# A change to a kernel

A Trainium2 kernel in Tile for eight cores. Each change is traced through the code before it is run; then its result is given, and at the end why.

## The inputs

From the reference program:

~~~python
kernel_name = 'mk_adj_preln_d2_adj_r2_1636cf'
~~~

The reference program's inputs, by name, type and shape, before any split over the cores:

~~~text
x: bfloat16 [4096, 128]
adj: bfloat16 [4096, 4096]
L0_gnn_embed: bfloat16 [128, 128]
L0_gnn_layer: bfloat16 [256, 128]
L0_gnn_embed_bias: bfloat16 [128]
L0_gnn_layer_bias: bfloat16 [128]
L1_gnn_weight: bfloat16 [128, 128]
L1_gnn_bias: bfloat16 [128]
~~~

## The kernel

This version passes the check below. Parts that the changes do not touch are left out, as marked.

~~~python
import contextlib
import ml_dtypes
import numpy as np
import concourse.bass as bass
from concourse import mybir
F32 = mybir.dt.float32
BF16 = mybir.dt.bfloat16
U16 = mybir.dt.uint16
I32 = mybir.dt.int32
U32 = mybir.dt.uint32
AF = mybir.ActivationFunctionType
OP = mybir.AluOpType
AX = mybir.AxisListType
GROUPS = [list(range(8))]
LN_EPS = 1e-5
EPS = 1e-7
MAX_TANH = float(np.float32(1.0 - 1e-6))
MAX_TANH2 = float(np.float32(np.float64(np.float32(1.0 - 1e-6)) ** 2))
STEP = 640.0
BIG = 262144.0
SIGN = 32768.0
TINY = 1e-30
NEG_MIN = float(np.finfo(np.float32).min)
def input_shard_spec():
    c8 = ("core_a", "core_b", "hbm")
    return {"x": (c8, None), "adj": (c8, None)}
def bq(ap, n=128):
    return ap.unsqueeze(2).to_broadcast([128, 4, n])
def bf2(ap):
    return ap.unsqueeze(1).to_broadcast([128, 2, 4])
def bf(ap):
    return ap.unsqueeze(1).to_broadcast([128, 4, ap.shape[-1]])
def kernel(tc, ins, outs):
    nc = tc.nc
    V, S, G, T = nc.vector, nc.scalar, nc.gpsimd, nc.tensor
# ... lines 36 to 44 left out
    limit_np = np.tile(np.repeat([32, 128, 256, 384], 4), (128, 1))
    slot_np = (4 + p[:, None] // 32 == np.arange(8)[None, :]).astype(np.float32)
    const2_np = np.concatenate([digit_np, before_np, np.ones((128, 128)), limit_np, slot_np], axis=1)
    count_d = nc.inline_tensor(np.tile(np.arange(1, 385), (128, 1)).astype(np.uint16), name="const_count")
    const2_d = nc.inline_tensor(const2_np.astype(np.float32).astype(bf16), name="const_rank")
    tab = nc.dram_tensor("pool_table", [4097, 128], BF16)
    with contextlib.ExitStack() as st:
# ... lines 52 to 54 left out
        ps = st.enter_context(tc.psum_pool(name="ps", bufs=1))
        def sb(name, shape, dt=F32):
            return pool.tile(shape, dt, name=name)
# ... lines 58 to 61 left out
        ident, tri = cm[:, 0:128], cm[:, 128:256]
# ... lines 63 to 65 left out
        G.dma_start(out=b1[:], in_=ins["L0_gnn_embed_bias"][:].partition_broadcast(128))
        an = [pool.tile([128, 4, 512], BF16, tag=f"an{c}", name=f"an{c}") for c in range(8)]
# ... lines 68 to 70 left out
        wl = sb("wl", [128, 2, 128], BF16)
        G.dma_start(out=wl[:], in_=ins["L0_gnn_layer"][:, :].rearrange("(c k) f -> k c f", c=2))
        b2 = sb("b2", [128, 128], BF16)
        G.dma_start(out=b2[:], in_=ins["L0_gnn_layer_bias"][:].partition_broadcast(128))
# ... lines 75 to 77 left out
        digit, before, ones2 = cm2[:, 0:8], cm2[:, 8:136], cm2[:, 136:264]
        limit, slot = cm2[:, 264:280], cm2[:, 280:288]
        count = sb("count", [128, 384], U16)
        ones = sb("ones", [128, 1], BF16)
# ... lines 82 to 84 left out
        ex = sb("ex", [128, 4])
# ... lines 86 to 90 left out
        accw = sb("accw", [128, 1024], BF16)
        accd = sb("accd", [128, 512], BF16)
        at = sb("at", [128, 32, 512], BF16)
        w16 = sb("w16", [128, 32, 512], U16)
        uid = [0]
        def sc(shape=(128, 4)):
            uid[0] += 1
            return pool.tile(list(shape), F32, name=f"sc{uid[0]}")
        def tt(in0, in1, op, shape=(128, 4)):
            o = sc(shape)
            V.tensor_tensor(out=o[:], in0=in0, in1=in1, op=op)
            return o
        def ts(in0, s1, op0, s2=None, op1=None):
            o = sc()
            if op1 is None:
                V.tensor_scalar(out=o[:], in0=in0, scalar1=s1, scalar2=None, op0=op0)
            else:
                V.tensor_scalar(out=o[:], in0=in0, scalar1=s1, scalar2=s2, op0=op0, op1=op1)
            return o
        def stt(in0, s, in1, op0, op1):
            o = sc()
            V.scalar_tensor_tensor(out=o[:], in0=in0, scalar=s, in1=in1, op0=op0, op1=op1)
            return o
        def roots(s2):
            c = ts(s2, TINY, OP.max)
            ri = sc()
            G.tensor_tensor(out=ri[:], in0=c[:], in1=ex[:], op=OP.pow)
            return tt(c[:], ri[:], OP.mult)[:], ri[:]
        def lam(s2):
            lo = ts(s2, EPS * EPS, OP.max)
            cl = ts(s2, EPS * EPS, OP.max, MAX_TANH2, OP.min)
            rn = sc()
            G.tensor_tensor(out=rn[:], in0=lo[:], in1=ex[:], op=OP.pow)
            l2 = sc()
            S.activation(l2[:], cl[:], AF.Ln, bias=1.0, scale=-1.0)
            n = stt(rn[:], 1.0 / MAX_TANH, cl[:], OP.max, OP.mult)
            l1 = sc()
            S.activation(l1[:], n[:], AF.Ln, bias=1.0)
            t = stt(l2[:], -0.5, l1[:], OP.mult, OP.add)
            return t, rn[:]
        def mobius(nv, rgg, gb, y2, y2p):
            th = sc()
            S.activation(th[:], nv, AF.Tanh)
            s = tt(th[:], rgg, OP.mult)
            x2 = tt(th[:], th[:], OP.mult)
            a0 = stt(s[:], 2.0, gb, OP.mult, OP.mult)
            den = stt(x2[:], y2, a0[:], OP.mult, OP.add)
            be = ts(x2[:], -1.0, OP.mult, 1.0, OP.add)
            dc = ts(den[:], 1.0, OP.add, EPS, OP.max)
            a1 = ts(a0[:], y2p, OP.add)
            rd = sc()
            V.reciprocal(rd[:], dc[:])
            al = tt(s[:], a1[:], OP.mult)
            return al, be, rd, den, a1, x2
        def rowstats(src, mv, q):
            st6 = sc((128, 6))
            V.bn_stats(out=st6[:], in_=src)
            V.bn_aggr(out=mv[:, q], in_=st6[:])
        def rowstats4(srcs, mv):
            st6 = sc((128, 4, 6))
            for q in range(4):
                V.bn_stats(out=st6[:, q], in_=srcs[q])
            for q in range(4):
                V.bn_aggr(out=mv[:, q], in_=st6[:, q])
        def gather(tag, name, src, shape=[128, 8, 512]):
            dst = pool.tile(shape, BF16, tag=tag, name=name)
            with tc.collective(replica_groups=GROUPS, shared_outs=[dst[:]], sems=1) as cc:
                (recv,) = cc.sems
                inc = cc.remote_dma_broadcast_einops(dst[:], src[:], remote_sem=recv, repeat="R p f -> S p R f")
                cc.wait_inc(recv, inc, acquire=[dst[:]])
            return dst
        def bias_col(w, b, name):
            junk = pool.tile([128, 128], F32, tag="jk", name=name + "_j")
            col = sb(name + "_c", [128, 1])
            V.scalar_tensor_tensor(out=junk[:], in0=w, scalar=1.0, in1=b[:], op0=OP.mult, op1=OP.mult, accum_out=col[:])
            colb = sb(name + "_cb", [128, 1], BF16)
            V.tensor_copy(out=colb[:], in_=col[:])
            return colb
        def sumsq(b, name):
            junk = pool.tile([128, 128], F32, tag="jk", name=name + "_j")
            col = sb(name, [128, 1])
            V.scalar_tensor_tensor(out=junk[:], in0=b[:], scalar=1.0, in1=b[:], op0=OP.mult, op1=OP.mult, accum_out=col[:])
            colp = sb(name + "p", [128, 1])
            V.tensor_scalar(out=colp[:], in0=col[:], scalar1=1.0, scalar2=None, op0=OP.add)
            return col, colp
        def warm(func):
            junk = sc((128, 1))
            S.activation(junk[:], hot[:], func)
        def at_tr(n):
            r, u = divmod(n, 2)
            tag = "tp" if n % 5 in (0, 3) else "xr"
            tpa = ps.tile([128, 1024], BF16, tag=tag, bufs=2 if tag == "tp" else 3, name="tpa")
            for v in range(2):
                for q in range(4):
                    src = an[r][:, q].rearrange("p (k s) -> p s k", s=4)[:, 2 * u + v]
                    T.transpose(tpa[:, v * 512 + q * 128 : v * 512 + (q + 1) * 128], src, ident)
            return tpa
        def at_ev(n, tpa, eng):
            dst = at[:, 2 * n : 2 * n + 2].rearrange("p t i -> p (t i)")
            if eng == "a":
                S.copy(dst, tpa[:])
            else:
                V.tensor_copy(out=dst, in_=tpa[:])
        smc = ps.tile([128, 256], F32, tag="sm", bufs=1, name="smc")
        cnt = smc[:, 16:144].rearrange("p (q t) -> p q t", q=4)
        mks = {}
        def mask(r):
            mk = mkp.tile([128, 4, 512], BF16, name="mk")
            V.tensor_scalar(
                out=mk[:].rearrange("p t i -> p (t i)"),
                in0=at[:, 4 * r : 4 * r + 4].rearrange("p t i -> p (t i)"),
                scalar1=0.0, scalar2=None, op0=OP.not_equal,
            )
            mks[r] = mk
        xrs = {}
        def rank_mm(t):
            mk = mks[t // 4]
            xr = ps.tile([128, 512], F32, tag="xr", bufs=3, name="xr")
            T.matmul(xr[:], lhsT=tri, rhs=mk[:, t % 4], start=True, stop=True)
            for q in range(4):
                T.matmul(cnt[:, q, t : t + 1], lhsT=mk[:, t % 4, q * 128 : (q + 1) * 128], rhs=ones[:], start=True, stop=True)
            xrs[t] = xr
        def rank_ev(t, eng):
            xr = xrs.pop(t)
            if eng == "a":
                S.activation(w16[:, t], xr[:], AF.Relu, bias=nbig[:])
            else:
                V.tensor_scalar(out=w16[:, t], in0=xr[:], scalar1=BIG - SIGN, scalar2=0.0, op0=OP.subtract, op1=OP.max)
        m1 = {}
        def first_mask(r):
            m1[r] = pool.tile([128, 4, 512], BF16, tag=f"an{r}", name=f"m1_{r}")
            V.tensor_scalar(
                out=m1[r][:].rearrange("p t i -> p (t i)"),
                in0=w16[:, 4 * r : 4 * r + 4].rearrange("p t i -> p (t i)"),
                scalar1=SIGN, scalar2=None, op0=OP.is_equal,
            )
        cds_ps = []
        def codes(t):
            if not cds_ps:
                for k in range(2):
                    cds_ps.append(ps.tile([128, 2, 256], F32, tag="tp", bufs=2, name=f"cd{k}"))
            r, qj = divmod(t, 4)
            for q in range(4):
                dst = cds_ps[q // 2][:, q % 2].rearrange("p (r o s) -> p r o s", r=8, s=4)[:, r, :, qj]
                T.matmul(dst, lhsT=w16[:, t, q * 128 : (q + 1) * 128].bitcast(BF16), rhs=digit, start=True, stop=True)
        queue = list(range(32))
        order = []
        def fill_mm(k=1):
            for _ in range(k):
                if queue:
                    t = queue.pop(0)
                    rank_mm(t)
                    order.append(t)
        pending_codes = []
        def fill_ev(eng):
            if order:
                t = order.pop(0)
                rank_ev(t, eng)
                pending_codes.append(t)
        def fill_codes(keep=2):
            while len(pending_codes) > keep:
                codes(pending_codes.pop(0))
        PE, ACT, DVE = mybir.EngineType.PE, mybir.EngineType.Activation, mybir.EngineType.DVE
        with tc.manual_schedule(engines={PE, ACT, DVE}):
            warm(AF.Ln)
            h = sb("h", [128, 4, 128], BF16)
            sqj = sb("sqj", [128, 4, 128])
            mv, s2u, gg, rs, rs2 = sc((128, 4, 2)), sc(), sc(), sc(), sc()
            ta0 = at_tr(0)
            ta1 = at_tr(1)
# ... lines 261 to 265 left out
            G.tensor_tensor(out=rs[:], in0=vpe[:], in1=ex[:], op=OP.pow)
            tp = ps.tile([128, 512], BF16, tag="acc", bufs=1, name="tp")
            for q in range(4):
                T.transpose(tp[:, q * 128 : (q + 1) * 128], h[:, q], ident)
            hT = pool.tile([128, 512], BF16, tag="hT", name="hT")
            V.tensor_copy(out=hT[:], in_=tp[:])
            V.reciprocal(rs2[:], vpe[:])
            junk = ps.tile([128, 512], F32, tag="acc", bufs=1, name="junk")
            def keep_warm(k):
                for _ in range(k):
                    T.matmul(junk[:, 0:256], lhsT=ident, rhs=cm[:, 0:256], start=True, stop=True)
            g = ps.tile([128, 4, 128], F32, tag="w", bufs=1, name="g")
            for q in range(4):
                T.matmul(g[:, q], lhsT=hT[:, q * 128 : (q + 1) * 128], rhs=we[:], start=True, stop=True)
            s2h = tt(s2u[:], rs2[:], OP.mult)
# ... lines 281 to 284 left out
            for q in range(4):
# ... lines 286 to 321 left out
            keep_warm(8)
            def mob(th, rgg, gb, y2, y2p):
                s = tt(th[:], rgg[:], OP.mult)
                x2 = tt(th[:], th[:], OP.mult)
                a0 = stt(s[:], 2.0, gb[:], OP.mult, OP.mult)
                den = stt(x2[:], y2[:], a0[:], OP.mult, OP.add)
                be = ts(x2[:], -1.0, OP.mult, 1.0, OP.add)
                dc = ts(den[:], 1.0, OP.add, EPS, OP.max)
                a1 = ts(a0[:], y2p[:], OP.add)
                rd = sc()
                V.reciprocal(rd[:], dc[:])
                al = tt(s[:], a1[:], OP.mult)
                return al, be, rd, den, a1, x2
# ... lines 335 to 343 left out
            t1 = pool.tile([128, 4, 128], F32, tag="t1", name="t1")
            t2 = pool.tile([128, 4, 128], F32, tag="t2", name="t2")
# ... lines 346 to 357 left out
            v0 = pool.tile([128, 4, 128], BF16, tag="v0", name="v0")
            for q in range(4):
                if q % 2:
                    S.activation(v0[:, q], t1[:, q], AF.Copy, scale=rl[:, q : q + 1])
                else:
                    V.tensor_scalar(out=v0[:, q], in0=t1[:, q], scalar1=rl[:, q : q + 1], scalar2=None, op0=OP.mult)
            g0 = gather("ga", "g0", v0[:].rearrange("p q f -> p (q f)"))
            warm(AF.Tanh)
            tas = {3: ta3, 4: ta4, 5: ta5, 6: ta6, 7: ta7}
            for n in range(3, 16):
                at_ev(n, tas.pop(n), "a" if n % 5 in (1, 3) else "v")
                if n + 5 < 16:
                    tas[n + 5] = at_tr(n + 5)
# ... lines 371 to 375 left out
            l1b = bias_col(wl[:, 0], b2, "l1b")
            l2b = bias_col(wl[:, 1], b2, "l2b")
            y2, y2p = sumsq(b2, "y2")
            for r in range(8):
                mask(r)
            hq1 = sb("hq1", [128, 4, 128])
            ss1 = sc()
            mt = ps.tile([128, 512], F32, tag="acc", bufs=1, name="mt")
            for t in range(32):
                T.matmul(mt[:], lhsT=g0[:, t // 4, (t % 4) * 128 : (t % 4 + 1) * 128], rhs=at[:, t], start=(t == 0), stop=(t == 31))
                if t == 5:
                    for q in range(4):
                        T.matmul(smc[:, 4 + q : 5 + q], lhsT=hT[:, q * 128 : (q + 1) * 128], rhs=l1b[:], start=True, stop=True)
                    hq1p = ps.tile([128, 4, 128], F32, tag="w", bufs=1, name="hq1p")
# ... lines 390 to 393 left out
                    for q in range(4):
                        S.activation(sqj[:, q], hq1[:, q], AF.Square, accum_out=ss1[:, q : q + 1])
                if t >= 8 and t % 3 == 0:
# ... lines 397 to 399 left out
            mT = pool.tile([128, 512], BF16, tag="mT", name="mT")
            msq = pool.tile([128, 512], BF16, tag="msq", name="msq")
            S.activation(msq[:], mt[:], AF.Square)
            V.tensor_copy(out=mT[:], in_=mt[:])
            msb = ps.tile([128, 8], F32, tag="xr", bufs=3, name="msb")
            for q in range(4):
                T.matmul(msb[:, q : q + 1], lhsT=msq[:, q * 128 : (q + 1) * 128], rhs=ones[:], start=True, stop=True)
            mc = ts(msb[:, 0:4], TINY, OP.max)
            rm = sc()
            G.tensor_tensor(out=rm[:], in0=mc[:], in1=ex[:], op=OP.pow)
            mqp = ps.tile([128, 4, 128], F32, tag="w", bufs=1, name="mqp")
            for q in range(4):
                T.matmul(mqp[:, q], lhsT=mT[:, q * 128 : (q + 1) * 128], rhs=wl[:, 1], start=True, stop=True)
            for q in range(4):
                T.matmul(msb[:, 4 + q : 5 + q], lhsT=mT[:, q * 128 : (q + 1) * 128], rhs=l2b[:], start=True, stop=True)
            fill_mm(2)
            mq = sb("mq", [128, 4, 128])
            S.copy(mq[:], mqp[:])
            mm, cr = sc(), sc()
            for q in range(4):
                V.scalar_tensor_tensor(out=sqj[:, q], in0=mq[:, q], scalar=1.0, in1=hq1[:, q], op0=OP.mult, op1=OP.mult, accum_out=cr[:, q : q + 1])
                if q == 1:
                    rootm = tt(mc[:], rm[:], OP.mult)
            thm = sc()
            S.activation(thm[:], rootm[:], AF.Tanh)
            t1 = pool.tile([128, 4, 128], F32, tag="t1", name="t1b")
            t2 = pool.tile([128, 4, 128], F32, tag="t2", name="t2b")
            for q in (0, 1):
                S.activation(t1[:, q], mq[:, q], AF.Square, accum_out=mm[:, q : q + 1])
            for q in (2, 3):
                V.scalar_tensor_tensor(out=t1[:, q], in0=mq[:, q], scalar=1.0, in1=mq[:, q], op0=OP.mult, op1=OP.mult, accum_out=mm[:, q : q + 1])
                if q == 2:
                    th2 = tt(thm[:], thm[:], OP.mult)
                    ram = tt(thm[:], rm[:], OP.mult)
                    nc2 = tt(th2[:], s2h[:], OP.add)
            warm(AF.Ln)
            loc = ts(nc2[:], EPS * EPS, OP.max)
# ... lines 437 to 440 left out
            qv = sb("qv", [128, 4, 128])
            def make_qv(q):
                V.scalar_tensor_tensor(out=qv[:, q], in0=mq[:, q], scalar=ram[:, q : q + 1], in1=hq1[:, q], op0=OP.mult, op1=OP.add)
            u1 = tt(ram[:], mm[:], OP.mult)
            u2 = stt(cr[:], 2.0, u1[:], OP.mult, OP.add)
            u3 = tt(u2[:], ram[:], OP.mult)
            gg2 = tt(u3[:], ss1[:], OP.add)
# ... lines 448 to 450 left out
            gb2 = tt(msb[:, 4:8], ram[:], OP.mult)
            make_qv(0)
            ncl = stt(rnc[:], 1.0 / MAX_TANH, clc[:], OP.max, OP.mult)
            S.activation(l1c[:], ncl[:], AF.Ln, bias=1.0)
            warm(AF.Tanh)
            gb2 = tt(gb2[:], gl1[:], OP.add)
            kc = tt(rnc[:], ggq[:], OP.mult)
            make_qv(1)
# ... lines 459 to 463 left out
            make_qv(2)
            make_qv(3)
# ... lines 466 to 469 left out
            for k in range(7):
# ... lines 471 to 473 left out
            x1 = sb("x1", [128, 4, 128])
            h1 = pool.tile([128, 4, 128], BF16, tag="v0", name="h1")
# ... lines 476 to 486 left out
            for q in range(4):
                if q == 3:
                    S.activation(h1[:, q], t1[:, q], AF.Copy, scale=rs1[:, q : q + 1])
                else:
                    V.tensor_scalar(out=h1[:, q], in0=t1[:, q], scalar1=rs1[:, q : q + 1], scalar2=None, op0=OP.mult)
            g1 = gather("gb", "g1", h1[:].rearrange("p q f -> p (q f)"))
# ... lines 493 to 499 left out
            ut = ps.tile([128, 512], F32, tag="acc", bufs=1, name="ut")
            for t in range(32):
                T.matmul(ut[:], lhsT=g1[:, t // 4, (t % 4) * 128 : (t % 4 + 1) * 128], rhs=at[:, t], start=(t == 0), stop=(t == 31))
            cds = pool.tile([128, 4, 256], F32, tag="ga", name="cds")
# ... lines 504 to 507 left out
            some = sb("some", [128, 4, 32])
# ... lines 509 to 533 left out
            J = sb("J", [128, 4, 8])
# ... lines 535 to 547 left out
            first_mask(0)
            uT = pool.tile([128, 512], BF16, tag="mT", name="uT")
            pT = pool.tile([128, 512], BF16, tag="msq", name="pT")
            pr = [sb(f"pr{k}", [128, 256], BF16) for k in range(2)]
            prw = pool.tile([128, 512], BF16, tag="hT", name="prw")
            zps, pts = [], []
            for hf in range(2):
                hs = slice(hf * 256, (hf + 1) * 256)
                S.copy(uT[:, hs], ut[:, hs])
                zp = ps.tile([128, 256], F32, tag="w" if hf == 0 else "xr", bufs=1 if hf == 0 else 3, name="zp")
# ... lines 558 to 562 left out
            for hf in range(2):
                pt = ps.tile([128, 256], BF16, tag="xr", bufs=3, name="pt")
# ... lines 565 to 573 left out
            g2 = [pool.tile([128, 8, 256], BF16, tag=f"gs{k}", name=f"g2_{k}") for k in range(2)]
            with tc.collective(replica_groups=GROUPS, shared_outs=[g2[0][:], table, g2[1][:]], sems=3) as cc:
# ... lines 576 to 578 left out
                for dst, sem in ((g2[0][:], 0), (table, 1), (g2[1][:], 2)):
                    cc.wait_inc(cc.sems[sem], incs[sem], acquire=[dst])
            pos = smc[:, 144:160]
            indf = ind[:].rearrange("p c q -> p (c q)")
# ... lines 583 to 594 left out
            X = sb("X", [128, 4, 384], BF16)
# ... lines 596 to 602 left out
            XP = sb("XP", [128, 4, 4, 32], BF16)
# ... lines 604 to 615 left out
            idxc = sb("idxc", [128, 3, 8], I32)
# ... lines 617 to 625 left out
            V.tensor_tensor(out=mx1b[:], in0=mx1[:], in1=nok[:], op=OP.mult)
            def fetch(name, idx):
                dst = sb(name, [128, 128], BF16)
                G.indirect_dma_start(out=dst[:], out_offset=None, in_=tab[:, :], in_offset=bass.IndirectOffsetOnAxis(ap=idx, axis=0))
                return dst
            gp = fetch("gp", idxp[:])
            ga = [fetch(f"ga{k}", idxc[:, 0, k : k + 1]) for k in range(4)]
            gb = [fetch(f"gb{k}", idxc[:, 1, k : k + 1]) for k in range(2)]
            gd = fetch("gd", idxc[:, 2, 0:1])
            first_mask(1)
            first_mask(2)
            XT = sb("XT", [128, 3, 512], BF16)
            for e in range(3):
                xtp = ps.tile([128, 512], BF16, tag="xr", bufs=3, name="xtp")
# ... lines 640 to 642 left out
            mxt = ps.tile([1, 128], BF16, tag="acc", bufs=1, name="mxt")
# ... lines 644 to 646 left out
            V.memset(accw[:], 0.0)
            V.memset(accd[:], 0.0)
            for r in range(3, 8):
                first_mask(r)
            degb = ts(deg[:], 0.0, OP.is_equal, NEG_MIN, OP.mult)
            x1d = sb("x1d", [128, 4, 128])
            V.tensor_tensor(out=x1d[:], in0=x1[:], in1=bq(degb[:]), op=OP.add)
            def first_mm(t, tag, bufs):
                w = ps.tile([128, 512], F32, tag=tag, bufs=bufs, name="pw")
                r, q = divmod(t, 4)
                T.matmul(w[:], lhsT=g2[q // 2][:, r, (q % 2) * 128 : (q % 2 + 1) * 128], rhs=m1[r][:, q], start=True, stop=True)
                return w
            def direct(w):
                V.tensor_tensor(out=accd[:], in0=w[:], in1=accd[:], op=OP.max)
            tiles = [4 * r + q for half in range(2) for r in range(8) for q in (2 * half, 2 * half + 1)]
            for k in range(0, 32, 8):
                grp = tiles[k : k + 8]
                for j in range(3):
                    cp = rot.tile([128, 1024], BF16, tag="cp", name="cp")
# ... lines 666 to 671 left out
                if k == 16:
                    gpt = ps.tile([128, 128], BF16, tag="acc", bufs=1, name="gpt")
                    T.transpose(gpt[:], gp[:], ident)
                    gpm = sb("gpm", [128, 32], BF16)
                    V.tensor_reduce(out=gpm[:], in_=gpt[:].rearrange("f (s e) -> f e s", s=4), axis=AX.X, op=OP.max)
                    gpb = ps.tile([32, 128], BF16, tag="acc", bufs=1, name="gpb")
                    T.transpose(gpb[:], gpm[:], ident)
                    V.tensor_tensor(out=ga[0][:], in0=ga[0][:], in1=ga[1][:], op=OP.max)
                    V.tensor_tensor(out=ga[2][:], in0=ga[2][:], in1=ga[3][:], op=OP.max)
                    V.tensor_tensor(out=ga[0][0:32], in0=gpb[:], in1=ga[0][0:32], op=OP.max)
                    V.tensor_tensor(out=gb[0][:], in0=gb[0][:], in1=gb[1][:], op=OP.max)
                    V.tensor_tensor(out=ga[0][:], in0=ga[0][:], in1=ga[2][:], op=OP.max)
                    et = ps.tile([128, 512], F32, tag="w", bufs=1, name="et")
                    for e, src in enumerate((ga[0], gb[0], gd)):
                        T.matmul(et[:], lhsT=src[:], rhs=XT[:, e], start=(e == 0), stop=(e == 2))
            direct(et)
            V.tensor_tensor(out=accd[:], in0=accw[:, 0:512], in1=accd[:], op=OP.max)
# ... lines 689 to 691 left out
        with tc.For_i(1, nmax, 1):
            for t in range(32):
                mr = rot.tile([128, 512], BF16, tag="cp", name="mr")
                V.tensor_scalar(out=mr[:], in0=w16[:, t], scalar1=thr[:], scalar2=None, op0=OP.is_equal)
                w = ps.tile([128, 512], F32, tag="xr", bufs=3, name="pw2")
# ... lines 697 to 700 left out
        V.tensor_tensor(out=accd[:], in0=accw[:, 512:1024], in1=accd[:], op=OP.max)
        outr = out[:, :].rearrange("(r p q) f -> p r q f", r=8, q=4)
        ogs = []
        os_ = []
        for hf in range(2):
            fp = ps.tile([128, 2, 128], BF16, tag="tp", bufs=2, name="fp")
# ... lines 707 to 711 left out
            ogs.append(pool.tile([128, 8, 256], BF16, tag=("gb", "gs0")[hf], name=f"og{hf}"))
        with tc.collective(replica_groups=GROUPS, shared_outs=[ogs[0][:], ogs[1][:]], sems=2) as cc:
# ... lines 714 to 717 left out
            for k in range(2):
                cc.wait_inc(cc.sems[k], incs[k], acquire=[ogs[k][:]])
        for hf in range(2):
            nc.sync.dma_start(out=outr[:, :, 2 * hf : 2 * hf + 2], in_=ogs[hf][:].rearrange("p r (q f) -> p r q f", q=2))
~~~

## The check

Each version is built for the chip and then run in the instruction-level simulator with its race detector on. The run must end, and the outputs must be finite and agree with the reference within bounds. A version can fail by a data race, a semaphore race, a deadlock, NaN or inf, wrong values, a read of memory that it has not written, or a refusal by the build. The simulator fills memory that was never written with NaN and refuses most reads of bytes that still belong to an earlier tile. Tile gives a tile its slot at its first write; tiles of one tag take their slots in the order in which the code first writes them, while other ready work may be reordered; a deadlock over slots is found when the kernel is built.

## Change 1, to the kernel above

~~~diff
--- before.py
+++ after.py
@@ -90,6 +90,8 @@
         V.memset(zrow[:], 0.0)
         accw = sb("accw", [128, 1024], BF16)
         accd = sb("accd", [128, 512], BF16)
+        V.memset(accw[:], 0.0)
+        V.memset(accd[:], 0.0)
         at = sb("at", [128, 32, 512], BF16)
         w16 = sb("w16", [128, 32, 512], U16)
         uid = [0]
@@ -111,37 +113,6 @@
             o = sc()
             V.scalar_tensor_tensor(out=o[:], in0=in0, scalar=s, in1=in1, op0=op0, op1=op1)
             return o
-        def roots(s2):
-            c = ts(s2, TINY, OP.max)
-            ri = sc()
-            G.tensor_tensor(out=ri[:], in0=c[:], in1=ex[:], op=OP.pow)
-            return tt(c[:], ri[:], OP.mult)[:], ri[:]
-        def lam(s2):
-            lo = ts(s2, EPS * EPS, OP.max)
-            cl = ts(s2, EPS * EPS, OP.max, MAX_TANH2, OP.min)
-            rn = sc()
-            G.tensor_tensor(out=rn[:], in0=lo[:], in1=ex[:], op=OP.pow)
-            l2 = sc()
-            S.activation(l2[:], cl[:], AF.Ln, bias=1.0, scale=-1.0)
-            n = stt(rn[:], 1.0 / MAX_TANH, cl[:], OP.max, OP.mult)
-            l1 = sc()
-            S.activation(l1[:], n[:], AF.Ln, bias=1.0)
-            t = stt(l2[:], -0.5, l1[:], OP.mult, OP.add)
-            return t, rn[:]
-        def mobius(nv, rgg, gb, y2, y2p):
-            th = sc()
-            S.activation(th[:], nv, AF.Tanh)
-            s = tt(th[:], rgg, OP.mult)
-            x2 = tt(th[:], th[:], OP.mult)
-            a0 = stt(s[:], 2.0, gb, OP.mult, OP.mult)
-            den = stt(x2[:], y2, a0[:], OP.mult, OP.add)
-            be = ts(x2[:], -1.0, OP.mult, 1.0, OP.add)
-            dc = ts(den[:], 1.0, OP.add, EPS, OP.max)
-            a1 = ts(a0[:], y2p, OP.add)
-            rd = sc()
-            V.reciprocal(rd[:], dc[:])
-            al = tt(s[:], a1[:], OP.mult)
-            return al, be, rd, den, a1, x2
         def rowstats(src, mv, q):
             st6 = sc((128, 6))
             V.bn_stats(out=st6[:], in_=src)
@@ -152,13 +123,20 @@
                 V.bn_stats(out=st6[:, q], in_=srcs[q])
             for q in range(4):
                 V.bn_aggr(out=mv[:, q], in_=st6[:, q])
-        def gather(tag, name, src, shape=[128, 8, 512]):
-            dst = pool.tile(shape, BF16, tag=tag, name=name)
-            with tc.collective(replica_groups=GROUPS, shared_outs=[dst[:]], sems=1) as cc:
-                (recv,) = cc.sems
-                inc = cc.remote_dma_broadcast_einops(dst[:], src[:], remote_sem=recv, repeat="R p f -> S p R f")
-                cc.wait_inc(recv, inc, acquire=[dst[:]])
-            return dst
+        def gather(tags, name, srcs):
+            dsts = [pool.tile([128, 8, 256], BF16, tag=tags[k], name=f"{name}_{k}") for k in range(2)]
+            with tc.collective(replica_groups=GROUPS, shared_outs=[d[:] for d in dsts], sems=2) as cc:
+                incs = [
+                    cc.remote_dma_broadcast_einops(dsts[k][:], srcs[k][:].rearrange("p q f -> p (q f)"), remote_sem=cc.sems[k], repeat="R p f -> S p R f")
+                    for k in range(2)
+                ]
+                for k in range(2):
+                    cc.wait_inc(cc.sems[k], incs[k], acquire=[dsts[k][:]])
+            return dsts
+        half_tiles = [4 * r + q for half in range(2) for r in range(8) for q in (2 * half, 2 * half + 1)]
+        def block(gs, t):
+            r, q = divmod(t, 4)
+            return gs[q // 2][:, r, (q % 2) * 128 : (q % 2 + 1) * 128]
         def bias_col(w, b, name):
             junk = pool.tile([128, 128], F32, tag="jk", name=name + "_j")
             col = sb(name + "_c", [128, 1])
@@ -176,9 +154,11 @@
         def warm(func):
             junk = sc((128, 1))
             S.activation(junk[:], hot[:], func)
-        def at_tr(n):
+        tr_count = [0]
+        def at_tr(n, _=None):
             r, u = divmod(n, 2)
-            tag = "tp" if n % 5 in (0, 3) else "xr"
+            tag = "tp" if tr_count[0] % 5 in (0, 3) else "xr"
+            tr_count[0] += 1
             tpa = ps.tile([128, 1024], BF16, tag=tag, bufs=2 if tag == "tp" else 3, name="tpa")
             for v in range(2):
                 for q in range(4):
@@ -251,19 +231,16 @@
             while len(pending_codes) > keep:
                 codes(pending_codes.pop(0))
         PE, ACT, DVE = mybir.EngineType.PE, mybir.EngineType.Activation, mybir.EngineType.DVE
-        with tc.manual_schedule(engines={PE, ACT, DVE}):
+        with tc.manual_schedule(engines={PE, ACT, DVE, mybir.EngineType.Pool}):
             warm(AF.Ln)
             h = sb("h", [128, 4, 128], BF16)
             sqj = sb("sqj", [128, 4, 128])
             mv, s2u, gg, rs, rs2 = sc((128, 4, 2)), sc(), sc(), sc(), sc()
-            ta0 = at_tr(0)
-            ta1 = at_tr(1)
             rowstats4([xs[:, q] for q in range(4)], mv)
             for q in range(4):
                 V.tensor_scalar(out=h[:, q], in0=xs[:, q], scalar1=mv[:, q, 0:1], scalar2=0.0, op0=OP.subtract, op1=OP.max)
                 S.activation(sqj[:, q], h[:, q], AF.Square, accum_out=s2u[:, q : q + 1])
             vpe = ts(mv[:, :, 1], LN_EPS, OP.add)
-            G.tensor_tensor(out=rs[:], in0=vpe[:], in1=ex[:], op=OP.pow)
             tp = ps.tile([128, 512], BF16, tag="acc", bufs=1, name="tp")
             for q in range(4):
                 T.transpose(tp[:, q * 128 : (q + 1) * 128], h[:, q], ident)
@@ -277,11 +254,14 @@
             g = ps.tile([128, 4, 128], F32, tag="w", bufs=1, name="g")
             for q in range(4):
                 T.matmul(g[:, q], lhsT=hT[:, q * 128 : (q + 1) * 128], rhs=we[:], start=True, stop=True)
+            ta0 = at_tr(0)
+            ta1 = at_tr(1)
             s2h = tt(s2u[:], rs2[:], OP.mult)
             lo = ts(s2h[:], EPS * EPS, OP.max)
             cl = ts(s2h[:], EPS * EPS, OP.max, MAX_TANH2, OP.min)
             rn, l1, l2 = sc(), sc(), sc()
             G.tensor_tensor(out=rn[:], in0=lo[:], in1=ex[:], op=OP.pow)
+            G.tensor_tensor(out=rs[:], in0=vpe[:], in1=ex[:], op=OP.pow)
             for q in range(4):
                 S.activation(sqj[:, q], g[:, q], AF.Square, accum_out=gg[:, q : q + 1])
             at_ev(0, ta0, "v")
@@ -355,35 +335,43 @@
             rl0 = tt(rd[:], rnw[:], OP.mult)
             tw = stt(l2w[:], -0.5, l1w[:], OP.mult, OP.add)
             rl = tt(rl0[:], tw[:], OP.mult)
-            v0 = pool.tile([128, 4, 128], BF16, tag="v0", name="v0")
+            v0 = [pool.tile([128, 2, 128], BF16, tag=f"v0_{k}", name=f"v0_{k}") for k in range(2)]
             for q in range(4):
                 if q % 2:
-                    S.activation(v0[:, q], t1[:, q], AF.Copy, scale=rl[:, q : q + 1])
+                    S.activation(v0[q // 2][:, q % 2], t1[:, q], AF.Copy, scale=rl[:, q : q + 1])
                 else:
-                    V.tensor_scalar(out=v0[:, q], in0=t1[:, q], scalar1=rl[:, q : q + 1], scalar2=None, op0=OP.mult)
-            g0 = gather("ga", "g0", v0[:].rearrange("p q f -> p (q f)"))
-            warm(AF.Tanh)
-            tas = {3: ta3, 4: ta4, 5: ta5, 6: ta6, 7: ta7}
-            for n in range(3, 16):
-                at_ev(n, tas.pop(n), "a" if n % 5 in (1, 3) else "v")
-                if n + 5 < 16:
-                    tas[n + 5] = at_tr(n + 5)
+                    V.tensor_scalar(out=v0[q // 2][:, q % 2], in0=t1[:, q], scalar1=rl[:, q : q + 1], scalar2=None, op0=OP.mult)
+            g0 = gather(("ga0", "ga1"), "g0", v0)
             G.dma_start(out=b3[:], in_=ins["L1_gnn_bias"][:].unsqueeze(1))
             G.dma_start(out=cm2[:], in_=const2_d[:, :])
             G.dma_start(out=wg[:], in_=ins["L1_gnn_weight"][:, :])
             G.dma_start(out=count[:], in_=count_d[:, :])
             G.dma_start(out=tab[0:1, :], in_=zrow[:])
+            mt = ps.tile([128, 512], F32, tag="acc", bufs=1, name="mt")
+            ahead = [3, 4, 5, 6, 7]
+            tas = dict(zip(ahead, (ta3, ta4, ta5, ta6, ta7)))
+            waiting = [8, 10, 12, 14, 9, 11, 13, 15]
+            steps = ahead + waiting
+            for k, n in enumerate(steps[:9]):
+                at_ev(n, tas.pop(n), "a" if k % 5 in (1, 3) else "v")
+                if waiting:
+                    m = waiting.pop(0)
+                    tas[m] = at_tr(m)
             l1b = bias_col(wl[:, 0], b2, "l1b")
             l2b = bias_col(wl[:, 1], b2, "l2b")
             y2, y2p = sumsq(b2, "y2")
-            for r in range(8):
-                mask(r)
             hq1 = sb("hq1", [128, 4, 128])
             ss1 = sc()
-            mt = ps.tile([128, 512], F32, tag="acc", bufs=1, name="mt")
-            for t in range(32):
-                T.matmul(mt[:], lhsT=g0[:, t // 4, (t % 4) * 128 : (t % 4 + 1) * 128], rhs=at[:, t], start=(t == 0), stop=(t == 31))
-                if t == 5:
+            rest = steps[9:]
+            for k, t in enumerate(half_tiles):
+                T.matmul(mt[:], lhsT=block(g0, t), rhs=at[:, t], start=(k == 0), stop=(k == 31))
+                if k in (1, 4, 7, 10) and rest:
+                    n = rest.pop(0)
+                    at_ev(n, tas.pop(n), "a" if len(rest) % 2 else "v")
+                if k == 12:
+                    for r in range(8):
+                        mask(r)
+                if k == 14:
                     for q in range(4):
                         T.matmul(smc[:, 4 + q : 5 + q], lhsT=hT[:, q * 128 : (q + 1) * 128], rhs=l1b[:], start=True, stop=True)
                     hq1p = ps.tile([128, 4, 128], F32, tag="w", bufs=1, name="hq1p")
@@ -391,88 +379,71 @@
                         T.matmul(hq1p[:, q], lhsT=hT[:, q * 128 : (q + 1) * 128], rhs=wl[:, 0], start=True, stop=True)
                     for q in range(4):
                         S.activation(hq1[:, q], hq1p[:, q], AF.Copy, scale=rs[:, q : q + 1])
-                    for q in range(4):
-                        S.activation(sqj[:, q], hq1[:, q], AF.Square, accum_out=ss1[:, q : q + 1])
-                if t >= 8 and t % 3 == 0:
+                    warm(AF.Tanh)
+                if 16 <= k <= 27 and k % 2 == 0:
                     fill_mm()
                     fill_ev("a")
             gl1 = tt(smc[:, 4:8], rs[:], OP.mult)
             mT = pool.tile([128, 512], BF16, tag="mT", name="mT")
             msq = pool.tile([128, 512], BF16, tag="msq", name="msq")
             S.activation(msq[:], mt[:], AF.Square)
-            V.tensor_copy(out=mT[:], in_=mt[:])
-            msb = ps.tile([128, 8], F32, tag="xr", bufs=3, name="msb")
-            for q in range(4):
-                T.matmul(msb[:, q : q + 1], lhsT=msq[:, q * 128 : (q + 1) * 128], rhs=ones[:], start=True, stop=True)
-            mc = ts(msb[:, 0:4], TINY, OP.max)
+            S.copy(mT[:], mt[:])
+            for q in range(4):
+                T.matmul(smc[:, 8 + q : 9 + q], lhsT=msq[:, q * 128 : (q + 1) * 128], rhs=ones[:], start=True, stop=True)
+            mc = ts(smc[:, 8:12], TINY, OP.max)
             rm = sc()
             G.tensor_tensor(out=rm[:], in0=mc[:], in1=ex[:], op=OP.pow)
-            mqp = ps.tile([128, 4, 128], F32, tag="w", bufs=1, name="mqp")
-            for q in range(4):
-                T.matmul(mqp[:, q], lhsT=mT[:, q * 128 : (q + 1) * 128], rhs=wl[:, 1], start=True, stop=True)
-            for q in range(4):
-                T.matmul(msb[:, 4 + q : 5 + q], lhsT=mT[:, q * 128 : (q + 1) * 128], rhs=l2b[:], start=True, stop=True)
-            fill_mm(2)
-            mq = sb("mq", [128, 4, 128])
-            S.copy(mq[:], mqp[:])
-            mm, cr = sc(), sc()
-            for q in range(4):
-                V.scalar_tensor_tensor(out=sqj[:, q], in0=mq[:, q], scalar=1.0, in1=hq1[:, q], op0=OP.mult, op1=OP.mult, accum_out=cr[:, q : q + 1])
-                if q == 1:
-                    rootm = tt(mc[:], rm[:], OP.mult)
+            mq = ps.tile([128, 4, 128], F32, tag="w", bufs=1, name="mq")
+            for q in range(4):
+                T.matmul(mq[:, q], lhsT=mT[:, q * 128 : (q + 1) * 128], rhs=wl[:, 1], start=True, stop=True)
+            for q in range(4):
+                T.matmul(smc[:, 12 + q : 13 + q], lhsT=mT[:, q * 128 : (q + 1) * 128], rhs=l2b[:], start=True, stop=True)
+            rootm = tt(mc[:], rm[:], OP.mult)
             thm = sc()
             S.activation(thm[:], rootm[:], AF.Tanh)
-            t1 = pool.tile([128, 4, 128], F32, tag="t1", name="t1b")
-            t2 = pool.tile([128, 4, 128], F32, tag="t2", name="t2b")
-            for q in (0, 1):
-                S.activation(t1[:, q], mq[:, q], AF.Square, accum_out=mm[:, q : q + 1])
-            for q in (2, 3):
-                V.scalar_tensor_tensor(out=t1[:, q], in0=mq[:, q], scalar=1.0, in1=mq[:, q], op0=OP.mult, op1=OP.mult, accum_out=mm[:, q : q + 1])
-                if q == 2:
-                    th2 = tt(thm[:], thm[:], OP.mult)
-                    ram = tt(thm[:], rm[:], OP.mult)
-                    nc2 = tt(th2[:], s2h[:], OP.add)
             warm(AF.Ln)
+            th2 = tt(thm[:], thm[:], OP.mult)
+            ram = tt(thm[:], rm[:], OP.mult)
+            nc2 = tt(th2[:], s2h[:], OP.add)
+            gb2 = tt(smc[:, 12:16], ram[:], OP.mult)
+            fill_mm(3)
             loc = ts(nc2[:], EPS * EPS, OP.max)
             clc = ts(nc2[:], EPS * EPS, OP.max, MAX_TANH2, OP.min)
             rnc, l1c, l2c = sc(), sc(), sc()
             G.tensor_tensor(out=rnc[:], in0=loc[:], in1=ex[:], op=OP.pow)
             S.activation(l2c[:], clc[:], AF.Ln, bias=1.0, scale=-1.0)
+            t1 = pool.tile([128, 4, 128], F32, tag="t1", name="t1b")
+            t2 = pool.tile([128, 4, 128], F32, tag="t2", name="t2b")
             qv = sb("qv", [128, 4, 128])
-            def make_qv(q):
+            gg2 = sc()
+            for q in range(4):
                 V.scalar_tensor_tensor(out=qv[:, q], in0=mq[:, q], scalar=ram[:, q : q + 1], in1=hq1[:, q], op0=OP.mult, op1=OP.add)
-            u1 = tt(ram[:], mm[:], OP.mult)
-            u2 = stt(cr[:], 2.0, u1[:], OP.mult, OP.add)
-            u3 = tt(u2[:], ram[:], OP.mult)
-            gg2 = tt(u3[:], ss1[:], OP.add)
+            for q in range(4):
+                V.scalar_tensor_tensor(out=t1[:, q], in0=qv[:, q], scalar=1.0, in1=qv[:, q], op0=OP.mult, op1=OP.mult, accum_out=gg2[:, q : q + 1])
+                if q == 1:
+                    ncl = stt(rnc[:], 1.0 / MAX_TANH, clc[:], OP.max, OP.mult)
+            S.activation(l1c[:], ncl[:], AF.Ln, bias=1.0)
+            warm(AF.Tanh)
             ggq = ts(gg2[:], TINY, OP.max)
             rgq = sc()
             G.tensor_tensor(out=rgq[:], in0=ggq[:], in1=ex[:], op=OP.pow)
-            gb2 = tt(msb[:, 4:8], ram[:], OP.mult)
-            make_qv(0)
-            ncl = stt(rnc[:], 1.0 / MAX_TANH, clc[:], OP.max, OP.mult)
-            S.activation(l1c[:], ncl[:], AF.Ln, bias=1.0)
-            warm(AF.Tanh)
             gb2 = tt(gb2[:], gl1[:], OP.add)
             kc = tt(rnc[:], ggq[:], OP.mult)
-            make_qv(1)
             tcn = stt(l2c[:], -0.5, l1c[:], OP.mult, OP.add)
             tkc = tt(tcn[:], kc[:], OP.mult)
             nv2 = tt(tkc[:], rgq[:], OP.mult)
             thq = sc()
             S.activation(thq[:], nv2[:], AF.Tanh)
-            make_qv(2)
-            make_qv(3)
             fill_ev("a")
             al2, be2, rd2, _, _, _ = mob(thq, rgq, gb2, y2, y2p)
             for q in range(4):
                 S.activation(t2[:, q], b2[:], AF.Copy, scale=be2[:, q : q + 1])
-            for k in range(7):
+            for k in range(8):
                 fill_ev("a")
                 fill_codes(1)
                 fill_mm()
             x1 = sb("x1", [128, 4, 128])
-            h1 = pool.tile([128, 4, 128], BF16, tag="v0", name="h1")
+            h1 = [pool.tile([128, 2, 128], BF16, tag=f"v0_{k}", name=f"h1_{k}") for k in range(2)]
             mv1 = sc((128, 4, 2))
             for q in range(4):
                 V.scalar_tensor_tensor(out=t1[:, q], in0=qv[:, q], scalar=al2[:, q : q + 1], in1=t2[:, q], op0=OP.mult, op1=OP.add)
@@ -485,11 +456,8 @@
             for q in range(4):
                 V.tensor_scalar(out=t1[:, q], in0=x1[:, q], scalar1=mv1[:, q, 0:1], scalar2=0.0, op0=OP.subtract, op1=OP.max)
             for q in range(4):
-                if q == 3:
-                    S.activation(h1[:, q], t1[:, q], AF.Copy, scale=rs1[:, q : q + 1])
-                else:
-                    V.tensor_scalar(out=h1[:, q], in0=t1[:, q], scalar1=rs1[:, q : q + 1], scalar2=None, op0=OP.mult)
-            g1 = gather("gb", "g1", h1[:].rearrange("p q f -> p (q f)"))
+                V.tensor_scalar(out=h1[q // 2][:, q % 2], in0=t1[:, q], scalar1=rs1[:, q : q + 1], scalar2=None, op0=OP.mult)
+            g1 = gather(("gb0", "gb1"), "g1", h1)
             k = 0
             while queue or order:
                 fill_ev("v" if k % 2 else "a")
@@ -498,9 +466,9 @@
                 fill_mm()
             fill_codes(0)
             ut = ps.tile([128, 512], F32, tag="acc", bufs=1, name="ut")
-            for t in range(32):
-                T.matmul(ut[:], lhsT=g1[:, t // 4, (t % 4) * 128 : (t % 4 + 1) * 128], rhs=at[:, t], start=(t == 0), stop=(t == 31))
-            cds = pool.tile([128, 4, 256], F32, tag="ga", name="cds")
+            for k, t in enumerate(half_tiles):
+                T.matmul(ut[:], lhsT=block(g1, t), rhs=at[:, t], start=(k == 0), stop=(k == 31))
+            cds = pool.tile([128, 4, 256], F32, tag="cds", name="cds")
             S.activation(cds[:, 0:2], cds_ps[0][:], AF.Copy, scale=-(2.0**122))
             S.activation(cds[:, 2:4], cds_ps[1][:], AF.Copy, scale=-(2.0**122))
             cmx = sb("cmx", [128, 4, 32])
@@ -545,7 +513,11 @@
             V.tensor_tensor(out=jh[:, :, 1], in0=J[:], in1=jh[:, :, 0], op=OP.subtract)
             b3f = sb("b3f", [128, 1])
             V.tensor_copy(out=b3f[:], in_=b3[:])
-            first_mask(0)
+            for r in range(4):
+                first_mask(r)
+            degb = ts(deg[:], 0.0, OP.is_equal, NEG_MIN, OP.mult)
+            x1d = sb("x1d", [128, 4, 128])
+            V.tensor_tensor(out=x1d[:], in0=x1[:], in1=bq(degb[:]), op=OP.add)
             uT = pool.tile([128, 512], BF16, tag="mT", name="uT")
             pT = pool.tile([128, 512], BF16, tag="msq", name="pT")
             pr = [sb(f"pr{k}", [128, 256], BF16) for k in range(2)]
@@ -571,7 +543,7 @@
                     S.copy(pr[1][:], pt[:])
                     S.copy(prw[:, 256:512], pr[1][:])
             table = tab[1:4097, :].rearrange("(R p q) f -> p R (q f)", R=8, q=4)
-            g2 = [pool.tile([128, 8, 256], BF16, tag=f"gs{k}", name=f"g2_{k}") for k in range(2)]
+            g2 = [pool.tile([128, 8, 256], BF16, tag=f"ga{k}", name=f"g2_{k}") for k in range(2)]
             with tc.collective(replica_groups=GROUPS, shared_outs=[g2[0][:], table, g2[1][:]], sems=3) as cc:
                 incs = []
                 for dst, src, sem in ((g2[0][:], pr[0][:], 0), (table, prw[:], 1), (g2[1][:], pr[1][:], 2)):
@@ -629,11 +601,9 @@
                 G.indirect_dma_start(out=dst[:], out_offset=None, in_=tab[:, :], in_offset=bass.IndirectOffsetOnAxis(ap=idx, axis=0))
                 return dst
             gp = fetch("gp", idxp[:])
-            ga = [fetch(f"ga{k}", idxc[:, 0, k : k + 1]) for k in range(4)]
-            gb = [fetch(f"gb{k}", idxc[:, 1, k : k + 1]) for k in range(2)]
-            gd = fetch("gd", idxc[:, 2, 0:1])
-            first_mask(1)
-            first_mask(2)
+            ga = [fetch(f"fa{k}", idxc[:, 0, k : k + 1]) for k in range(4)]
+            gb = [fetch(f"fb{k}", idxc[:, 1, k : k + 1]) for k in range(2)]
+            gd = fetch("fd", idxc[:, 2, 0:1])
             XT = sb("XT", [128, 3, 512], BF16)
             for e in range(3):
                 xtp = ps.tile([128, 512], BF16, tag="xr", bufs=3, name="xtp")
@@ -644,13 +614,8 @@
             T.transpose(mxt[:], mx1b[:], ident)
             mxi = sb("mxi", [1, 1], I32)
             V.tensor_reduce(out=mxi[:], in_=mxt[:], axis=AX.X, op=OP.max)
-            V.memset(accw[:], 0.0)
-            V.memset(accd[:], 0.0)
-            for r in range(3, 8):
+            for r in range(4, 8):
                 first_mask(r)
-            degb = ts(deg[:], 0.0, OP.is_equal, NEG_MIN, OP.mult)
-            x1d = sb("x1d", [128, 4, 128])
-            V.tensor_tensor(out=x1d[:], in0=x1[:], in1=bq(degb[:]), op=OP.add)
             def first_mm(t, tag, bufs):
                 w = ps.tile([128, 512], F32, tag=tag, bufs=bufs, name="pw")
                 r, q = divmod(t, 4)
@@ -658,9 +623,14 @@
                 return w
             def direct(w):
                 V.tensor_tensor(out=accd[:], in0=w[:], in1=accd[:], op=OP.max)
-            tiles = [4 * r + q for half in range(2) for r in range(8) for q in (2 * half, 2 * half + 1)]
             for k in range(0, 32, 8):
-                grp = tiles[k : k + 8]
+                grp = half_tiles[k : k + 8]
+                if k == 16:
+                    gpt = ps.tile([128, 128], BF16, tag="acc", bufs=1, name="gpt")
+                    T.transpose(gpt[:], gp[:], ident)
+                if k == 24:
+                    gpb = ps.tile([32, 128], BF16, tag="acc", bufs=1, name="gpb")
+                    T.transpose(gpb[:], gpm[:], ident)
                 for j in range(3):
                     cp = rot.tile([128, 1024], BF16, tag="cp", name="cp")
                     for v in range(2):
@@ -670,22 +640,20 @@
                     if j < 2:
                         direct(first_mm(grp[6 + j], "tp", 2))
                 if k == 16:
-                    gpt = ps.tile([128, 128], BF16, tag="acc", bufs=1, name="gpt")
-                    T.transpose(gpt[:], gp[:], ident)
                     gpm = sb("gpm", [128, 32], BF16)
                     V.tensor_reduce(out=gpm[:], in_=gpt[:].rearrange("f (s e) -> f e s", s=4), axis=AX.X, op=OP.max)
-                    gpb = ps.tile([32, 128], BF16, tag="acc", bufs=1, name="gpb")
-                    T.transpose(gpb[:], gpm[:], ident)
                     V.tensor_tensor(out=ga[0][:], in0=ga[0][:], in1=ga[1][:], op=OP.max)
                     V.tensor_tensor(out=ga[2][:], in0=ga[2][:], in1=ga[3][:], op=OP.max)
-                    V.tensor_tensor(out=ga[0][0:32], in0=gpb[:], in1=ga[0][0:32], op=OP.max)
                     V.tensor_tensor(out=gb[0][:], in0=gb[0][:], in1=gb[1][:], op=OP.max)
                     V.tensor_tensor(out=ga[0][:], in0=ga[0][:], in1=ga[2][:], op=OP.max)
-                    et = ps.tile([128, 512], F32, tag="w", bufs=1, name="et")
-                    for e, src in enumerate((ga[0], gb[0], gd)):
-                        T.matmul(et[:], lhsT=src[:], rhs=XT[:, e], start=(e == 0), stop=(e == 2))
+                if k == 24:
+                    V.tensor_tensor(out=ga[0][0:32], in0=gpb[:], in1=ga[0][0:32], op=OP.max)
+                    V.tensor_tensor(out=accd[:], in0=accw[:, 0:512], in1=accd[:], op=OP.max)
+            et = ps.tile([128, 512], F32, tag="w", bufs=1, name="et")
+            for e, src in enumerate((gb[0], gd, ga[0])):
+                T.matmul(et[:], lhsT=src[:], rhs=XT[:, (1, 2, 0)[e]], start=(e == 0), stop=(e == 2))
+            V.tensor_tensor(out=accd[:], in0=accw[:, 512:1024], in1=accd[:], op=OP.max)
             direct(et)
-            V.tensor_tensor(out=accd[:], in0=accw[:, 0:512], in1=accd[:], op=OP.max)
         thr = sb("thr", [128, 1])
         V.memset(thr[:], SIGN + STEP)
         nmax = nc.values_load(mxi[0:1, 0:1], min_val=0, max_val=128)
@@ -698,7 +666,6 @@
                 T.matmul(w[:], lhsT=g2[q // 2][:, r, (q % 2) * 128 : (q % 2 + 1) * 128], rhs=mr[:], start=True, stop=True)
                 V.tensor_tensor(out=accd[:], in0=w[:], in1=accd[:], op=OP.max)
             V.tensor_scalar(out=thr[:], in0=thr[:], scalar1=STEP, scalar2=None, op0=OP.add)
-        V.tensor_tensor(out=accd[:], in0=accw[:, 512:1024], in1=accd[:], op=OP.max)
         outr = out[:, :].rearrange("(r p q) f -> p r q f", r=8, q=4)
         ogs = []
         os_ = []
@@ -709,7 +676,7 @@
             o = sb(f"o{hf}", [128, 2, 128], BF16)
             V.tensor_tensor(out=o[:], in0=fp[:], in1=x1d[:, 2 * hf : 2 * hf + 2], op=OP.add)
             os_.append(o)
-            ogs.append(pool.tile([128, 8, 256], BF16, tag=("gb", "gs0")[hf], name=f"og{hf}"))
+            ogs.append(pool.tile([128, 8, 256], BF16, tag=("gb0", "gb1")[hf], name=f"og{hf}"))
         with tc.collective(replica_groups=GROUPS, shared_outs=[ogs[0][:], ogs[1][:]], sems=2) as cc:
             incs = [
                 cc.remote_dma_broadcast_einops(ogs[k][:], os_[k][:].rearrange("p q f -> p (q f)"), remote_sem=cc.sems[k], repeat="R p f -> S p R f")
~~~

### Trace

1. The diff, in order:
   - `accw`/`accd` memsets move to the top.
   - `roots`, `lam`, `mobius` go.
   - `gather` yields two [128,8,256] halves with two semaphores; `half_tiles` and `block` are new.
   - `at_tr` picks its PSUM tag by a call count.
   - Pool joins `manual_schedule`.
   - `ta0`/`ta1` move after the `g` matmuls; the `rs` pow moves after `rn`.
   - `v0`/`h1` become halves (tags `v0_0`, `v0_1`).
   - The `at` evacuations are reordered and partly moved into the `mt` loop; the masks move to k == 12.
   - `msb` becomes `smc[:, 8:16]`; `mq` stays in PSUM; `gg2` is summed directly.
   - `cds` gets its own tag; `g2` takes `ga0`/`ga1`; `og` takes `gb0`/`gb1`.
   - `first_mask`, `degb`, `x1d` move earlier; `gpt`, `gpb`, `et` and the final maxima move.

2. Memsets. Between the top and the rank loop no printed line writes `accw` or `accd`, so the zeros survive. The first readers, `direct` and the `accw` maximum, find written bytes.

3. Removed helpers. Printed code calls `mob` and inline chains, never the three removed names. Callers in omitted lines cannot be excluded.

4. Gather. `srcs[k][:]` is [128,2,128], rearranged to 256 columns, broadcast into [128,8,256]. `block(gs, t)` for t=0 gives gs[0][:,0,0:128]; for t=18 (r=4,q=2) gs[1][:,4,0:128]; for t=31 gs[1][:,7,128:256]. These match column q of core r. Each half has its own semaphore and its own `wait_inc` with `acquire`, so neither half's increments can satisfy the other's wait.

5. PSUM slots of the transposes. Counts 0 to 7 go to n=0 to 7 (taking the omitted calls as ordered), then n=8,10,12,14,9,11,13,15 get counts 8 to 15. Tag `tp` holds counts 0,3,5,8,10,13,15, the rest are `xr`. Entering the loop, `tp` holds 3,5 and `xr` holds 4,6,7: full. Could a transpose wait for a slot whose evacuation comes later?
   - k=0: evacuates 3 (tp), then 8 takes tp.
   - k=1: evacuates 4 (xr), 10 takes xr.
   - k=2: 5 (tp) makes way for 12.
   - k=3: 6 for 14, both xr.
   - k=4: 7 for 9, both xr.
   - k=5: 8 for 11, both tp.
   - k=6: 10 for 13, both xr.
   - k=7: 12 for 15, both tp.
   - k=8: evacuates 14, `waiting` is empty.

   Every trip frees the right tag first. Left live are 9,13 in xr and 11,15 in tp.

6. The `mt` loop. `half_tiles` starts 0,1,4,5,8,... up to 29 for k=0 to 15. Those t lie in n=0,2,...,14, all evacuated by then. The second half (t=2,3,6,7,...,31) needs odd n. n=1,3,5,7 were done; 9,11,13,15 are emitted at k=1,4,7,10. All precede k=16, so no matmul reads an unwritten `at`. The masks at k=12 come after the last evacuation. `rank_mm` begins at k=16, after the masks. The number of `mkp` buffers is in omitted lines. Fewer than eight would make late masks depend on rank matmuls, which the new order makes scarcer; that cannot be decided here.

7. `xr` in the rank stream. k=16,18,...,26 makes six `fill_mm`, each followed by `fill_ev`, leaving `order` empty. `fill_mm(3)` fills three slots, with `msb` no longer among them. The next `fill_ev` leaves two. Each of the eight trips evacuates to one and refills to two. The bound of three holds. The first `codes` wants both `tp` slots, which were free since k=10. `digit` comes from `cm2`, whose load is on Pool after g0, well before.

8. `smc[:, 8:16]`. The tile is 1 KiB, one bank, with 4:8, 16:144 and 144:160 otherwise named. Does `start=True` there damage `cnt`? The Trainium skill's PSUM page says `first_mm` clears bits over the whole bank, not data. Every matmul into `smc[:, 8:16]` and into `cnt` is a complete start/stop group, so no partial sum is lost there. PE writes against DVE reads of that bank are ordered within the tile. Can that order form a cycle? The 12:16 matmuls wait for DVE's `mc`, which needs only earlier PE work. `fill_mm(3)`'s counts wait for `gb2`, which needs `ram`, `thm`, `rootm`, `rm`: DVE, ACT and Pool work already issued earlier. No cycle.

9. `mq` in PSUM. `qv` reads `mq` and SBUF `hq1`: one PSUM input, as the PSUM page requires of VectorE. `gg2` accumulates |qv|², algebraically the old `ram²·mm + 2·ram·cr + ss1`. Tag `w` passes from `hq1p` (read by ACT at k=14) to `mq`, later to `zp`. `ss1` is now declared but neither written nor read in printed lines.

10. Pool order. `rn` needs `lo`, from `s2h` and `rs2`, which comes from `vpe`; `rs` is not an input, so placing it after `rn` makes no loop. `hT` and `g` use unscaled `h`. Later pows have inputs issued earlier on DVE. The gathers need only `v0`/`h1`. No Pool instruction stands ahead of its own prerequisite.

11. Slot reuse. Does `g2` in `ga0`/`ga1` overwrite a live `g0`? Its last reader is the `mt` loop, long before, and the collective names `g2` in `shared_outs`, which covers release before peers write. `cds` no longer shares that space. `og` takes `gb0`/`gb1` after `ut`. The names `fa`, `fb`, `fd` keep fetched tiles off these tags. SBUF use falls: minus 8 KiB for `gs`, minus 2 KiB for `mq`, plus 4 KiB for `cds`.

12. Moved masks and `degb`. `first_mask(0..3)` follows the drained rank queue, so `w16` is written; tags `an0` to `an3` were last read by transposes. The definition of `deg` is in omitted lines; `x1` exists.

13. Final phase. `gpt` at k=16 is read by `gpm` after that group; `gpb` is transposed at k=24 in the same single `acc` slot once `gpm` has read. The DVE instruction stands before the PE one and does not need it. The `ga[0]` maxima commute. `et` pairs gb[0] with XT 1, gd with 2, ga[0] with 0: same sums. `accw[:, 0:512]` is merged after the j loop of k=24, the last group; 512:1024 after it, before `For_i`. All 32 tiles are counted.

14. Nothing printed fails. The riskiest new access is the `mt` read of odd `at` blocks while their evacuations are interleaved; the pops at k in (1, 4, 7, 10), before k=16, close it. Remaining doubt lies in unseen lines: `mkp` buffers, `deg`, other users of `smc[:, 8:16]`. The forecast is a pass.

Verdict before the run: it passes the check (chance of passing: 77 in 100).

### Result

The version passed the check.

## Why change 1 passed

A near version deadlocked:

~~~text
concourse.bass_interp.DeadlockException: Deadlock detected!
Tile ga0_1312 (needed by I-1315, InstDMACopy from kernel.py::601) is waiting for a slot of tag 'ga0' (without tag= or offset=, a tile's tag is its name) of pool 'sb' (bufs=1); all of that tag's slots are held by g2_0_1227.
If the tiles on a line above must be live at the same time, raise bufs= for their tag or give some of them another tag.
Core 0, ins I-1318, InstRegisterMove from kernel.py::601 deadlocked waiting for instruction I-1315, InstDMACopy from kernel.py::601 to start in instruction I-1318
[cut]
~~~

From that version to this one:

~~~diff
--- before.py
+++ after.py
@@ -602,7 +602,7 @@
                 return dst
             gp = fetch("gp", idxp[:])
-            ga = [fetch(f"ga{k}", idxc[:, 0, k : k + 1]) for k in range(4)]
-            gb = [fetch(f"gb{k}", idxc[:, 1, k : k + 1]) for k in range(2)]
-            gd = fetch("gd", idxc[:, 2, 0:1])
+            ga = [fetch(f"fa{k}", idxc[:, 0, k : k + 1]) for k in range(4)]
+            gb = [fetch(f"fb{k}", idxc[:, 1, k : k + 1]) for k in range(2)]
+            gd = fetch("fd", idxc[:, 2, 0:1])
             XT = sb("XT", [128, 3, 512], BF16)
             for e in range(3):
~~~

The place where the near version broke is the name of the fetched tiles. The change puts `g2` on new tags: `g2 = [pool.tile([128, 8, 256], BF16, tag=f"ga{k}", ...)`, so `g2[0]` holds the slot of tag `ga0` until its last reader, `first_mm` and then the `For_i` loop. `fetch` calls `sb(name, ...)`, which passes no `tag=`, and the message states the rule: without `tag=` or `offset=` a tile's tag is its name, here in pool `sb` with bufs=1.

In the near version `fetch(f"ga{k}", ...)` therefore asked for tag `ga0` while `g2_0` held its only slot. The message says just that: `ga0_1312`, needed by the `InstDMACopy`, waits for a slot held by `g2_0_1227`. The fetch could start only after the last reads of `g2[0]`. The matmul into `et` needs the fetched rows, and `direct(et)` stands before the `For_i` loop that reads `g2[0]` again, so the cycle follows from the printed order; the message as cut names only the slot, its holder, the copy that waits for it and the register move behind that copy.

`fetch(f"fa{k}", ...)` gives each fetched tile a tag of its own. Before the change `g2` used `gs0`/`gs1`, and `g0` and `g1` used the tags `ga` and `gb`, so the names `ga0` to `ga3` met no other tag.

On a chip. No chip run of this version is shown, and a pass in the simulator leaves that open.

The trace in hindsight. The forecast was right. Step 11 decided it: "fetched tiles off these tags" is the line that closes the risk, though it gave neither the rule that a name is a tag nor the deadlock that would follow, and step 14 ranked the odd `at` blocks as riskiest instead. The recounted transposes (counts 8 to 15, each trip freeing the right tag), the evacuations at k = 1, 4, 7, 10 and the rank stream's bound of three hold. So does the space sum: `gs0`/`gs1` were 4 KiB each, `mq` 2 KiB, `cds` 4 KiB.

Steps 3, 5, 6, 12 and 14 rested on left-out lines (callers, the early `at_tr` calls, `mkp` buffers, `deg`, other users of `smc[:, 8:16]`); the pass settles these for the simulator.

To carry over. When a change gives a long-lived tile a new tag in a bufs=1 pool, compare that tag with the names of every tile made without `tag=` or `offset=`, f-string names included, since such a name is its tag.
